# A change to a kernel

A Trainium2 kernel in raw Bass. Each change is traced through the code before it is run; then its result is given, and at the end why.

## The inputs

From the reference program:

~~~python
kernel_name = 'mk_perceiver_d4_seqx_r8_a4b21f'
~~~

The reference program's inputs, by name, type and shape:

~~~text
x: float32 [32, 64, 256]
ctx_1024: float32 [32, 128, 128]
mask_BxS2_bf1: bool [32, 128]
L0_xattn_Wq: float32 [256, 2048]
L0_xattn_Wk: float32 [128, 1024]
L0_xattn_Wv: float32 [128, 1024]
L0_xattn_Wo: float32 [2048, 256]
L0_attn_W_in: float32 [256, 256]
L0_attn_b_in: float32 [256]
L0_attn_W_gate: float32 [256, 256]
L0_attn_b_gate: float32 [256]
L0_attn_forget_lambda: float32 [256]
L0_ffn_wg: float32 [8, 256]
L0_ffn_gate_w: float32 [8, 256, 512]
L0_ffn_up_w: float32 [8, 256, 512]
L0_ffn_down_w: float32 [8, 512, 256]
L0_ffn_shared_gate_w: float32 [256, 512]
L0_ffn_shared_up_w: float32 [256, 512]
L0_ffn_shared_down_w: float32 [512, 256]
L1_xattn_Wq: float32 [256, 256]
L1_xattn_bq: float32 [256]
L1_xattn_Wk: float32 [128, 256]
L1_xattn_bk: float32 [256]
L1_xattn_Wv: float32 [128, 256]
L1_xattn_bv: float32 [256]
L1_xattn_Wkv_dca: float32 [128, 512]
L1_xattn_bkv_dca: float32 [512]
L1_xattn_qn_w: float32 [16]
L1_xattn_qn_b: float32 [16]
L1_xattn_kn_w: float32 [16]
L1_xattn_kn_b: float32 [16]
L1_xattn_kn_dca_w: float32 [16]
L1_xattn_kn_dca_b: float32 [16]
L1_xattn_Wo: float32 [256, 256]
L1_xattn_bo: float32 [256]
L1_attn_Wq: float32 [256, 256]
L1_attn_bq: float32 [256]
L1_attn_Wk: float32 [64, 256]
L1_attn_bk: float32 [64]
L1_attn_Wv: float32 [64, 256]
L1_attn_bv: float32 [64]
L1_attn_Wo: float32 [256, 256]
L1_attn_bo: float32 [256]
L1_ffn_W_r: float32 [8, 256]
L1_ffn_b_r: float32 [8]
L1_ffn_W1: float32 [1024, 256]
L1_ffn_b1: float32 [1024]
L1_ffn_W2: float32 [256, 1024]
L1_ffn_b2: float32 [256]
L1_ffn_A1: float32 [8, 8, 256]
L1_ffn_B1: float32 [8, 1024, 8]
L1_ffn_A2: float32 [8, 8, 1024]
L1_ffn_B2: float32 [8, 256, 8]
L2_xattn_Wq: float32 [256, 256]
L2_xattn_bq: float32 [256]
L2_xattn_Wk: float32 [128, 256]
L2_xattn_bk: float32 [256]
L2_xattn_Wv: float32 [128, 256]
L2_xattn_bv: float32 [256]
L2_xattn_Wkv_dca: float32 [128, 512]
L2_xattn_bkv_dca: float32 [512]
L2_xattn_qn_w: float32 [16]
L2_xattn_qn_b: float32 [16]
L2_xattn_kn_w: float32 [16]
L2_xattn_kn_b: float32 [16]
L2_xattn_kn_dca_w: float32 [16]
L2_xattn_kn_dca_b: float32 [16]
L2_xattn_Wo: float32 [256, 256]
L2_xattn_bo: float32 [256]
L2_attn_ln_w: float32 [256]
L2_attn_ln_b: float32 [256]
L2_attn_Wk: float32 [256, 256]
L2_attn_Wv: float32 [256, 256]
L2_attn_Wr: float32 [256, 256]
L2_attn_Wo: float32 [256, 256]
L2_attn_mix_k: float32 [256]
L2_attn_mix_v: float32 [256]
L2_attn_mix_r: float32 [256]
L2_attn_time_decay: float32 [256]
L2_attn_current_token_weight: float32 [256]
L2_ffn_w_gating: float32 [2, 256, 1024]
L2_ffn_w_linear: float32 [1024, 256]
L3_xattn_Wq: float32 [256, 256]
L3_xattn_bq: float32 [256]
L3_xattn_Wk: float32 [128, 256]
L3_xattn_bk: float32 [256]
L3_xattn_Wv: float32 [128, 256]
L3_xattn_bv: float32 [256]
L3_xattn_Wkv_dca: float32 [128, 512]
L3_xattn_bkv_dca: float32 [512]
L3_xattn_qn_w: float32 [16]
L3_xattn_qn_b: float32 [16]
L3_xattn_kn_w: float32 [16]
L3_xattn_kn_b: float32 [16]
L3_xattn_kn_dca_w: float32 [16]
L3_xattn_kn_dca_b: float32 [16]
L3_xattn_Wo: float32 [256, 256]
L3_xattn_bo: float32 [256]
L3_attn_W_in: float32 [1024, 256]
L3_attn_conv_w: float32 [512, 4]
L3_attn_conv_b: float32 [512]
L3_attn_W_x: float32 [160, 512]
L3_attn_W_dt: float32 [512, 128]
L3_attn_b_dt: float32 [512]
L3_attn_A_log: float32 [512, 16]
L3_attn_Dp: float32 [512]
L3_attn_W_out: float32 [256, 512]
L3_ffn_W1: float32 [7, 256, 256]
L3_ffn_Wg: float32 [7, 256, 256]
L3_ffn_W2: float32 [7, 256, 256]
L3_ffn_Ws1: float32 [256, 256]
L3_ffn_Wsg: float32 [256, 256]
L3_ffn_Ws2: float32 [256, 256]
L3_ffn_gate_w: float32 [256, 7]
L3_ffn_gate_b: float32 [7]
L3_ffn_biases: float32 [7]
~~~

## The kernel

This version passes the check below. Parts that the changes do not touch are left out, as marked.

~~~python
from contextlib import ExitStack
import numpy as np
import concourse.bass as bass
from concourse import mybir
ALU = mybir.AluOpType
ACT = mybir.ActivationFunctionType
AX = mybir.AxisListType.X
F32 = mybir.dt.float32
BF16 = mybir.dt.bfloat16
U8 = mybir.dt.uint8
I32 = mybir.dt.int32
ts = bass.ts
P = 128
B, S, D = 32, 64, 256
T = B * S
H2 = D // P
CH = 512
NCH = T // CH
# ... lines 19 to 36 left out
def semaphores(nc, ctx, prefix, names):
    made = {n: nc.alloc_semaphore(prefix + n) for n in names.split()}
    ctx.callback(lambda: (nc.clear_and_free_semaphores(list(made.values())), nc.all_engine_barrier()))
    return made
def sb(k, ctx, name, shape, dt=F32):
    return ctx.enter_context(k.nc.sbuf_tensor(k.prefix + name, shape, dt))
def ps(k, ctx, name, shape, dt=F32):
    return ctx.enter_context(k.nc.psum_tensor(k.prefix + name, shape, dt))
# ... lines 45 to 47 left out
def layer_norm(k, src, dst, prefetch=None):
# ... lines 49 to 52 left out
    with ExitStack() as ctx:
        sem = semaphores(nc, ctx, k.prefix, "mean centred square var log rstd normed")
        square = sb(k, ctx, "square", [P, 2, H2, CH])
        rstd = sb(k, ctx, "rstd", [P, 2, CH])
        p_mean = ps(k, ctx, "p_mean", [P, NCH, CH])
        p_var = ps(k, ctx, "p_var", [P, NCH, CH])
# ... lines 59 to 66 left out
        def _(pe):
            with pe.Fori(0, NCH) as c:
                for a in range(H2):
                    mm = pe.matmul(p_mean[:, c, :], k.mean_ones[:, :], src[:, a, ts(c, CH)], start=a == 0, stop=a == H2 - 1)
                mm.then_inc(sem["mean"], 1)
            for c in range(NCH):
                pe.wait_ge(sem["square"], c + 1)
                for a in range(H2):
                    mm = pe.matmul(p_var[:, c, :], k.mean_ones[:, :], square[:, c % 2, a, :], start=a == 0, stop=a == H2 - 1)
                mm.then_inc(sem["var"], 1)
            keep_warm(pe, k, p_mean[:, 0, :], 3)
        @block.vector
        def _(v):
            with v.Fori(0, NCH) as c:
                v.wait_ge(sem["mean"], c + 1)
                v.tensor_tensor(dst[:, :, ts(c, CH)], src[:, :, ts(c, CH)], bcast(p_mean[:, c, :], 1, H2),
                                ALU.subtract).then_inc(sem["centred"], 1)
            for c in range(NCH):
                v.wait_ge(sem["rstd"], c + 1)
                v.wait_ge(sem["centred"], c + 1)
                v.tensor_tensor(dst[:, :, ts(c, CH)], dst[:, :, ts(c, CH)], bcast(rstd[:, c % 2, :], 1, H2),
                                ALU.mult).then_inc(sem["normed"], 1)
        @block.scalar
        def _(act):
            act.preload_act_table_set("natural_log_exp_and_others")
            def squares(c):
                act.wait_ge(sem["centred"], c + 1)
                if c >= 2:
                    act.wait_ge(sem["var"], c - 1)
                act.activation(square[:, c % 2, :, :], dst[:, :, ts(c, CH)], ACT.Square).then_inc(sem["square"], 1)
            def inverse(c):
                act.wait_ge(sem["var"], c + 1)
                if c >= 2:
                    act.wait_ge(sem["normed"], c - 1)
                act.activation(rstd[:, c % 2, :], p_var[:, c, :], ACT.Ln, bias=k.eps5[:, 0:1]).then_inc(sem["log"], 1)
                act.wait_ge(sem["log"], c + 1)
                act.activation(rstd[:, c % 2, :], rstd[:, c % 2, :], ACT.Exp, scale=-0.5).then_inc(sem["rstd"], 1)
            squares(0)
            for c in range(1, NCH):
                squares(c)
                inverse(c - 1)
            inverse(NCH - 1)
class Norm:
# ... lines 110 to 115 stand in the diff
        if own:
            self.square, self.rstd, self.p_mean, self.p_var = own
            return
        self.square = sb(k, ctx, name + "_square", [P, 2, H2, CH])
        self.rstd = sb(k, ctx, name + "_rstd", [P, 2, CH])
        self.p_mean = ps(k, ctx, name + "_p_mean", [P, banks, CH])
        self.p_var = ps(k, ctx, name + "_p_var", [P, banks, CH])
    def mean(self, pe, c):
        if c >= self.banks:
            pe.wait_ge(self.sem["ln_centred"], c - self.banks + 1)
        for a in range(H2):
            mm = pe.matmul(self.p_mean[:, c % self.banks, :], self.k.mean_ones[:, :], self.src[:, a, ts(c, CH)], start=a == 0, stop=a == H2 - 1)
        mm.then_inc(self.sem["ln_mean"], 1)
    def var(self, pe, c):
        pe.wait_ge(self.sem["ln_square"], c + 1)
        if c >= self.banks:
            pe.wait_ge(self.sem["ln_log"], c - self.banks + 1)
        for a in range(H2):
            mm = pe.matmul(self.p_var[:, c % self.banks, :], self.k.mean_ones[:, :], self.square[:, c % 2, a, :], start=a == 0, stop=a == H2 - 1)
        mm.then_inc(self.sem["ln_var"], 1)
    def centre(self, v, c):
        v.wait_ge(self.sem["ln_mean"], c + 1)
        v.tensor_tensor(self.dst[:, :, ts(c % self.ring, CH)], self.src[:, :, ts(c, CH)], bcast(self.p_mean[:, c % self.banks, :], 1, H2),
                        ALU.subtract).then_inc(self.sem["ln_centred"], 1)
    def scale(self, v, c):
        v.wait_ge(self.sem["ln_rstd"], c + 1)
        v.wait_ge(self.sem["ln_centred"], c + 1)
        v.tensor_tensor(self.dst[:, :, ts(c % self.ring, CH)], self.dst[:, :, ts(c % self.ring, CH)], bcast(self.rstd[:, c % 2, :], 1, H2),
                        ALU.mult).then_inc(self.sem["ln_normed"], 1)
    def squares(self, act, c):
        act.wait_ge(self.sem["ln_centred"], c + 1)
        if c >= 2:
            act.wait_ge(self.sem["ln_var"], c - 1)
        act.activation(self.square[:, c % 2, :, :], self.dst[:, :, ts(c % self.ring, CH)], ACT.Square).then_inc(self.sem["ln_square"], 1)
    def inverse(self, act, c):
        act.wait_ge(self.sem["ln_var"], c + 1)
        if c >= 2:
            act.wait_ge(self.sem["ln_normed"], c - 1)
        act.activation(self.rstd[:, c % 2, :], self.p_var[:, c % self.banks, :], ACT.Ln, bias=self.k.eps5[:, 0:1]).then_inc(self.sem["ln_log"], 1)
        act.wait_ge(self.sem["ln_log"], c + 1)
        act.activation(self.rstd[:, c % 2, :], self.rstd[:, c % 2, :], ACT.Exp, scale=-0.5).then_inc(self.sem["ln_rstd"], 1)
class Logits:
    SEMS = " raw raw_copied logits"
    def __init__(self, k, ctx, sem, ln, w_r, slots, p_l):
        self.k, self.sem, self.ln, self.w_r, self.slots, self.p_l = k, sem, ln, w_r, slots, p_l
        self.flat = sb(k, ctx, "raw_logits", [P, 2, P])
    def products(self, pe, c):
        pe.wait_ge(self.ln.sem["ln_normed"], c + 1)
# ... lines 164 to 179 left out
def gated_scan(k):
    nc = k.nc
    RING = 3
    with ExitStack() as ctx:
        k.prefix = "gs_"
        sem = semaphores(nc, ctx, "gs_", "ln1 ln2 lam proj gates sig alpha asq fix logged beta drive gated scanned added" + Norm.SEMS)
# ... lines 186 to 193 left out
        ln = Norm(k, ctx, sem, k.x, k.h)
# ... lines 195 to 203 left out
        def _(pe):
            def project(c, n):
                u = 2 * c + n
                pe.wait_ge(sem["ln_normed"], c + 1)
# ... lines 208 to 213 left out
            ln.mean(pe, 0)
            ln.mean(pe, 1)
            ln.var(pe, 0)
            ln.mean(pe, 2)
            ln.var(pe, 1)
            ln.mean(pe, 3)
            pe.wait_ge(s_w, 32)
            project(0, 0)
            ln.var(pe, 2)
            project(0, 1)
            ln.var(pe, 3)
# ... lines 225 to 228 left out
            keep_warm(pe, k, ln.p_mean[:, 0, :], 3)
        @block.scalar
        def _(act):
# ... lines 232 to 244 left out
            def root(c):
                act.wait_ge(sem["asq"], c + 1)
                act.activation(flat(beta, c), flat(beta, c), ACT.Ln, scale=-1.0, bias=k.one_eps6[:, 0:1]).then_inc(sem["logged"], 1)
                act.wait_ge(sem["logged"], c + 1)
                act.activation(flat(beta, c), flat(beta, c), ACT.Exp, scale=0.5).then_inc(sem["beta"], 1)
            act.preload_act_table_set("natural_log_exp_and_others")
            act.activation(lam[:, 0, :], lam_in, ACT.Abs).then_inc(sem["ln1"], 1)
            act.wait_ge(sem["ln1"], 1)
            act.activation(lam[:, 1, :], lam[:, 0, :], ACT.Exp, scale=-1.0).then_inc(sem["ln1"], 1)
            act.wait_ge(sem["ln1"], 2)
            act.activation(lam[:, 2, :], lam[:, 1, :], ACT.Ln, bias=1.0).then_inc(sem["ln1"], 1)
            ln.squares(act, 0)
            ln.squares(act, 1)
            ln.inverse(act, 0)
            ln.squares(act, 2)
            ln.inverse(act, 1)
            ln.squares(act, 3)
            ln.inverse(act, 2)
            ln.inverse(act, 3)
            for half in range(NCH // 2):
                act.preload_act_table(ACT.Sigmoid)
                for c in (2 * half, 2 * half + 1):
                    gates(c)
                act.preload_act_table_set("natural_log_exp_and_others")
# ... lines 269 to 275 left out
        def _(v):
# ... lines 277 to 279 left out
            def square(c):
# ... lines 281 to 284 left out
            def scan(c):
# ... lines 286 to 292 left out
                v.tensor_tensor(k.x[:, :, ts(c, CH)], k.x[:, :, ts(c, CH)], hs[:, c, :, :], ALU.add).then_inc(sem["added"], 1)
            ln.centre(v, 0)
            ln.centre(v, 1)
            v.wait_ge(sem["ln1"], 3)
# ... lines 297 to 315 left out
def cross_attention_wide(k):
    nc = k.nc
    NH, NG = 16, 8
    scale = float(1.0 / np.sqrt(128.0))
    with ExitStack() as ctx:
# ... lines 321 to 384 left out
        sem = semaphores(nc, ctx, "xw_", "q_proj q_copied scored masked_scores maxed shifted exped summed recip normed turned "
                                         "masked mixed mixed_read out_proj added")
# ... lines 387 to 406 left out
        def _(pe):
            def project_q(i, first=False):
                for q in range(4):
                    if q >= 2:
                        pe.wait_ge(sem["q_copied"], 4 * i + q - 1)
                    elif q == 1 and not first:
                        pe.wait_ge(sem["added"], i - 1)
# ... lines 414 to 495 left out
        def _(v):
            def add_out(i):
                v.wait_ge(sem["out_proj"], i + 1)
                v.tensor_tensor(k.x[:, :, ts(i, P)], k.x[:, :, ts(i, P)], p_q[:, 1, 0:D].rearrange("p (o t) -> p o t", o=H2),
                                ALU.add).then_inc(sem["added"], 1)
# ... lines 501 to 579 left out
def sparse_experts(k, layer, E, I, top, biases):
# ... lines 581 to 587 left out
    with ExitStack() as ctx:
# ... lines 589 to 594 left out
        before = sb(k, ctx, "before", [P, P])
# ... lines 596 to 624 left out
        def shared_gate_up(pe, sem, p_g, p_u, c, m, first=0):
# ... lines 626 to 632 left out
        def shared_down(pe, sem, p_d, c, first=0):
            if c > first:
                pe.wait_ge(sem["added"], c - first)
# ... lines 636 to 649 left out
        def shared_add(v, sem, p_d, c, first=0):
            v.wait_ge(sem["down"], c - first + 1)
            v.tensor_tensor(k.x[:, :, ts(c, CH)], k.x[:, :, ts(c, CH)], p_d[:, :, :], ALU.add).then_inc(sem["added"], 1)
        k.prefix = f"{layer}r_"
        with ExitStack() as pre:
            sem = semaphores(nc, pre, k.prefix, "shifted exped step picked counted based numbered sorted listed lists turned copied reset gated upped silued hidden down added" + Norm.SEMS + Logits.SEMS)
# ... lines 656 to 688 left out
            ln = Norm(k, pre, sem, k.x, k.h, banks=2, own=(spare[:, 0:4 * CH].rearrange("p (u a c) -> p u a c", u=2, a=H2),
# ... lines 690 to 946 left out
        with ExitStack() as mid:
            sem = semaphores(nc, mid, k.prefix, "turned_x x_copied gated upped silued hidden turned_h h_copied down y_copied "
                                                "s_gated s_upped s_silued s_hidden s_down s_added")
            late = {n: sem["s_" + n] for n in "gated upped silued hidden down added".split()}
# ... lines 951 to 1073 left out
        sem = semaphores(nc, ctx, k.prefix, "scaled combined folded")
# ... lines 1075 to 1115 left out
class PackedNorm:
    STEPS = "mean copied spread centred square var log rstd spread2 normed"
    SEMS = "".join(f" pn_{n}" for n in STEPS.split())
    def __init__(self, k, ctx, sem, src, dst, p_stat, p_wide, pick, s_c):
        self.pick, self.s_c = pick, s_c
        self.k, self.src, self.dst, self.p_stat, self.p_wide = k, src, dst, p_stat, p_wide
        self.sem = {n: sem[f"pn_{n}"] for n in self.STEPS.split()}
        self.square = sb(k, ctx, "pn_square", [P, 2, H2, CH])
# ... lines 1124 to 1126 left out
    def means(self, pe):
# ... lines 1128 to 1130 left out
        mm.then_inc(self.sem["mean"], 1)
    def copied(self, act):
        act.wait_ge(self.sem["mean"], 1)
# ... lines 1134 to 1142 left out
    def centre(self, v, c):
        v.wait_ge(self.sem["spread"], c // 2 + 1)
        v.tensor_tensor(self.dst[:, :, ts(c, CH)], self.src[:, :, ts(c, CH)], bcast(self.p_wide[:, c % 2, :], 1, H2),
                        ALU.subtract).then_inc(self.sem["centred"], 1)
    def squares(self, act, c):
        act.wait_ge(self.sem["centred"], c + 1)
        if c >= 2:
            act.wait_ge(self.sem["var"], 1)
        act.activation(self.square[:, c % 2, :, :], self.dst[:, :, ts(c, CH)], ACT.Square).then_inc(self.sem["square"], 1)
    def variances(self, pe, pair):
        pe.wait_ge(self.sem["copied"], 1)
        pe.wait_ge(self.sem["square"], 2 * pair + 2)
# ... lines 1155 to 1157 left out
        mm.then_inc(self.sem["var"], 1)
    def inverse(self, act):
        act.wait_ge(self.sem["var"], 2)
        act.activation(self.stat[:, 1, :], self.p_stat, ACT.Ln, bias=self.k.eps5[:, 0:1]).then_inc(self.sem["log"], 1)
        act.wait_ge(self.sem["log"], 1)
        act.activation(self.stat[:, 1, :], self.stat[:, 1, :], ACT.Exp, scale=-0.5).then_inc(self.sem["rstd"], 1)
    def spread_inverse(self, pe, pair):
        pe.wait_ge(self.sem["rstd"], 1)
# ... lines 1166 to 1171 left out
    def scale(self, v, c):
        v.wait_ge(self.sem["spread2"], c // 2 + 1)
        v.wait_ge(self.sem["centred"], c + 1)
        v.tensor_tensor(self.dst[:, :, ts(c, CH)], self.dst[:, :, ts(c, CH)], bcast(self.p_wide[:, c % 2, :], 1, H2),
                        ALU.mult).then_inc(self.sem["normed"], 1)
def cross_attention_narrow(k, layer):
# ... lines 1178 to 1184 left out
    with ExitStack() as ctx:
        k.prefix = f"{layer}x_"
        sem = semaphores(nc, ctx, k.prefix, "projected_half merged_keys merged merged_bias merged_out copied projected biased squared tallied logged inverse widened scaled ready out_bias "
# ... lines 1188 to 1210 left out
        square = sb(k, ctx, "square", [P, 2, H2, CH])
# ... lines 1212 to 1230 left out
        ln = PackedNorm(k, ctx, sem, k.x, k.h, p_v[:, :], p_tw, pick, s_c)
# ... lines 1232 to 1266 left out
        def _(pe):
            def merge_keys():
# ... lines 1269 to 1273 left out
                pe.matmul(p_c.rearrange("p n o -> p (n o)"), k.centre[:, :], k.vec(L + "in_biases"), start=True, stop=True, skip_group_check=True).then_inc(sem["merged_bias"], 1)
# ... lines 1275 to 1280 left out
            def merge_out():
                pe.wait_ge(s_o, 32)
                pe.wait_ge(sem["logged"], 1)
# ... lines 1284 to 1317 left out
            def tally(i):
                pe.wait_ge(s_h, 48)
                pe.wait_ge(sem["squared"], i + 1)
                if i >= 1:
                    pe.wait_ge(sem["logged"], i)
# ... lines 1323 to 1330 left out
                pe.wait_ge(sem["inverse"], i + 1)
# ... lines 1332 to 1350 left out
            def values(n):
                if n >= 1:
                    pe.wait_ge(sem["v_copied"], n)
                else:
                    pe.wait_ge(ln.sem["rstd"], 1)
                    pe.wait_ge(s_o, 32)
                pe.wait_ge(sem["logged"], tallied_before(n + 2))
# ... lines 1358 to 1368 left out
            def mix(n):
# ... lines 1370 to 1372 left out
                if n >= 2:
                    pe.wait_ge(sem["added"], n // 2)
# ... lines 1375 to 1386 left out
            def step(n):
# ... lines 1388 to 1401 left out
                for i, part in units:
                    if part == 1:
                        if n >= 2:
                            pe.wait_ge(sem["v_copied"], n - 1)
                        else:
                            pe.wait_ge(ln.sem["rstd"], 1)
# ... lines 1408 to 1445 left out
        def _(act):
# ... lines 1447 to 1461 left out
            def squares(i):
                act.wait_ge(sem["biased"], i + 1)
                if i >= 2:
                    act.wait_ge(sem["tallied"], i - 1)
                act.activation(square[:, i % 2, :, :], biased[:, i % 2, :, :], ACT.Square).then_inc(sem["squared"], 1)
# ... lines 1467 to 1476 left out
            def inverse(i):
                act.wait_ge(sem["tallied"], i + 1)
                if i >= 2:
                    act.wait_ge(sem["widened"], i - 1)
                act.activation(rv[:, i % 2, :], variance(i), ACT.Ln, bias=k.eps6[:, 0:1]).then_inc(sem["logged"], 1)
                act.wait_ge(sem["logged"], i + 1)
                if UNITS[i][0] == QN:
                    j = act.activation(rv[:, i % 2, :], rv[:, i % 2, :], ACT.Exp, scale=-0.5)
                else:
                    act.wait_ge(s_h, 48)
                    for m, (s0, s1) in enumerate(SEG):
                        j = act.activation(rv[:, i % 2, s0:s1], rv[:, i % 2, s0:s1], ACT.Exp, bias=own_rows[:, m:m + 1], scale=-0.5)
                j.then_inc(sem["inverse"], 1)
            def own(n, rows):
                return vx[rows, n % 2, :, :, :].rearrange("p o (r j) (s d) -> p (o r) (j s) d", j=2, s=2)[:, :, 0:4:3, :]
            def step(n):
# ... lines 1493 to 1499 left out
                if within(n, 2, B + 2):
# ... lines 1501 to 1504 left out
                    act.copy(own(m, slice(0, P)), p_v[:, 0:D].rearrange("p (g j d) -> p g j d", j=2, d=HD)).then_inc(sem["v_main"], 1)
                    act.wait_ge(sem["v_main"], m + 1)
                    act.copy(own(m, slice(0, DCA)), p_v[0:DCA, D:2 * D].rearrange("p (g j d) -> p g j d", j=2, d=HD)).then_inc(sem["v_copied"], 1)
# ... lines 1508 to 1553 left out
        def _(v):
# ... lines 1555 to 1559 left out
            def step(n):
# ... lines 1561 to 1585 left out
                if n >= 5 and n % 2 == 1:
# ... lines 1587 to 1589 left out
                    v.tensor_tensor(k.x[:, :, ts(t, P)], k.x[:, :, ts(t, P)], p_y, ALU.add).then_inc(sem["added"], 1)
# ... lines 1591 to 1664 left out
def self_attention(k):
# ... lines 1666 to 1669 left out
    scale = float(1.0 / np.sqrt(W))
    with ExitStack() as ctx:
# ... lines 1672 to 1690 left out
        with ExitStack() as pre:
# ... lines 1692 to 1698 left out
            def _(pe):
                def values(half):
# ... lines 1701 to 1751 left out
        with ExitStack() as mid:
            sem = semaphores(nc, mid, k.prefix, "q_spread scored maxed shifted exped turned turned_read mixed mixed_read returned recip weighed")
# ... lines 1754 to 1765 left out
            def _(pe):
# ... lines 1767 to 1794 left out
                def turn_back(i):
                    pe.wait_ge(sem["mixed_read"], i + 1)
                    if i >= 1:
                        pe.wait_ge(sem["weighed"], i)
# ... lines 1799 to 1828 left out
            def _(v):
# ... lines 1830 to 1837 left out
                def weigh(i):
# ... lines 1839 to 1844 left out
                    part.then_inc(sem["weighed"], 1)
# ... lines 1846 to 1867 left out
        sem = semaphores(nc, ctx, k.prefix, "out_proj added")
# ... lines 1869 to 1872 left out
        def _(pe):
# ... lines 1874 to 1880 left out
            pe.wait_ge(sem["added"], 1)
            keep_warm(pe, k, p_y[:, 0, 0, :], 3)
        @block.vector
        def _(v):
            for o in range(H2):
                v.wait_ge(sem["out_proj"], o + 1)
                xv = k.x[:, o, :].rearrange("p (n c) -> p c n", c=4)
                v.scalar_tensor_tensor(out=xv, in0=p_y[:, o, :, :], scalar=bo[:, o:o + 1], in1=xv, op0=ALU.add, op1=ALU.add).then_inc(sem["added"], 1)
def lora_moe(k):
# ... lines 1890 to 1893 left out
    with ExitStack() as ctx:
# ... lines 1895 to 1932 left out
        with ExitStack() as pre:
            sem = semaphores(nc, pre, k.prefix, "cleared low low_copied shifted exped step picked turned routed selected weights_read rest_read" + Norm.SEMS + Logits.SEMS)
# ... lines 1935 to 1947 left out
            ln = Norm(k, pre, sem, k.x, k.h, own=(sb(k, pre, "square", [P, 2, H2, CH]), sb(k, pre, "rstd", [P, 2, CH]), p_n[:, 0:1, :], p_n[:, 1:2, :]))
# ... lines 1949 to 2012 left out
            def _(act):
# ... lines 2014 to 2023 left out
                act.preload_act_table_set("natural_log_exp_and_others")
                ln.squares(act, 0)
                ln.squares(act, 1)
                ln.inverse(act, 0)
                ln.squares(act, 2)
                ln.inverse(act, 1)
                ln.squares(act, 3)
# ... lines 2031 to 2051 left out
            def _(v):
# ... lines 2053 to 2057 left out
                ln.centre(v, 0)
                ln.centre(v, 1)
                ln.scale(v, 0)
                ln.centre(v, 2)
                ln.scale(v, 1)
                ln.centre(v, 3)
# ... lines 2064 to 2088 left out
        sem = semaphores(nc, ctx, k.prefix, "first second gelued weighed summed low2 out z2 outer added f8_step")
# ... lines 2090 to 2098 left out
        def _(pe):
# ... lines 2100 to 2103 left out
            for c in range(NCH):
# ... lines 2105 to 2113 left out
                def third(m):
                    for j in range(2):
                        pe.wait_ge(sem["weighed"], 2 * (n + m) + j + 1)
# ... lines 2117 to 2119 left out
                    if m == 0:
                        pe.wait_ge(sem["added"], c + 1)
# ... lines 2122 to 2139 left out
        def _(act):
            act.preload_act_table(ACT.Gelu_apprx_tanh)
            act.sem_inc(sem["gelued"], 4)
            with act.Fori(0, NCH) as c:
                n = M * c
                def gelu(m, j):
# ... lines 2146 to 2148 left out
                    act.activation(hh[:, m % 2, j, :], p_h[:, m % 2, :], ACT.Gelu_apprx_tanh, bias=bias1[:, m:m + 1]).then_inc(sem["gelued"], 1)
# ... lines 2150 to 2153 left out
        def _(v):
            v.sem_inc(sem["added"], 1)
            v.sem_inc(sem["summed"], 2)
            v.wait_ge(s_f8, 32)
            with v.Fori(0, NCH) as c:
                n = M * c
                for m in range(M):
# ... lines 2161 to 2165 left out
                    elif m == 4:
                        v.wait_ge(sem["f8_step"], 4 * c + 2)
                        v.tensor_tensor(f8_ex[:, :], raw, f8_mg[:, :], ALU.add).then_inc(sem["f8_step"], 1)
                    elif m == 6:
                        v.wait_ge(sem["f8_step"], 4 * c + 3)
                        v.tensor_tensor(k.f8_weights[:, ts(c, PART)], f8_ex[:, :], f8_mg[:, :], ALU.subtract).then_inc(sem["f8_step"], 1)
                    elif m == 7:
                        v.wait_ge(sem["f8_step"], 4 * c + 4)
                    for j in range(2):
                        v.wait_ge(sem["gelued"], 2 * (n + m) + j + 5)
                        v.tensor_tensor(hh[:, m % 2, j, :], hh[:, m % 2, j, :], wb[:, j, ts(c, CH)], ALU.mult).then_inc(sem["weighed"], 1)
                    v.wait_ge(sem["weighed"], 2 * (n + m) + 2)
# ... lines 2178 to 2182 left out
                v.tensor_tensor(k.x[:, :, ts(c, CH)], k.x[:, :, ts(c, CH)], p_y[:, :, :], ALU.add).then_inc(sem["added"], 1)
def time_mixing(k):
    nc = k.nc
    L = "L2_attn_"
    S1 = S + 1
    N = H2 * CH
    with ExitStack() as ctx:
# ... lines 2190 to 2196 stand in the diff
        yp = sb(k, ctx, "y", [P, 2, H2, BCH, S1])
        diff = sb(k, ctx, "diff", [P, 2, H2, CH])
        mx = sb(k, ctx, "mixed", [P, 3, H2, CH])
        kp = sb(k, ctx, "keys", [P, 2, H2, BCH, S1])
        vv = sb(k, ctx, "values", [P, 2, H2, CH])
# ... lines 2202 to 2207 left out
        run = sb(k, ctx, "sums", [P, 2, N + 1])
        fo = sb(k, ctx, "weighted", [P, 2, H2, CH])
        p_p = ps(k, ctx, "p_p", [P, H2, CH])
# ... lines 2211 to 2216 stand in the diff
        block = ctx.enter_context(nc.Block())
        def flat(ap):
            return ap.rearrange("p o t -> p (o t)")
# ... lines 2220 to 2231 left out
        def _(pe):
# ... lines 2233 to 2240 left out
            def mean2(c):
                pe.wait_ge(sem["ln_normed"], c + 1)
                ln2.mean(pe, c)
            def project_out(c):
                if c >= 1:
                    pe.wait_ge(sem["added"], c)
                for o in range(H2):
                    pe.matmul(p_y[:, o, :], k.ident[:, :], k.h[:, o, ts(c, CH)], start=True, stop=False, skip_group_check=True)
                pe.wait_ge(sem["fused"], c + 1)
# ... lines 2250 to 2253 left out
            ln1.mean(pe, 0)
            ln1.mean(pe, 1)
            ln1.var(pe, 0)
            mean2(0)
            ln1.var(pe, 1)
            ln2.var(pe, 0)
            mean2(1)
            ln2.var(pe, 1)
            ln1.mean(pe, 2)
# ... lines 2263 to 2274 stand in the diff
                    mean2(c + 2)
                    ln2.var(pe, c + 2)
                project_out(c)
        @block.scalar
        def _(act):
# ... lines 2280 to 2287 left out
            def keep(c, n):
                for o in range(H2):
# ... lines 2290 to 2292 left out
                    elif n == 1:
                        if c >= 2:
                            act.wait_ge(sem["weighed"], 2 * (c - 1))
# ... lines 2296 to 2299 left out
            def gate(c):
                act.preload_act_table(ACT.Sigmoid)
                keep(c, 2)
                act.preload_act_table_set("natural_log_exp_and_others")
# ... lines 2304 to 2311 left out
            act.preload_act_table_set("natural_log_exp_and_others")
            act.activation(dec[:, 0, :], k.vec(L + "time_decay"), ACT.Exp).then_inc(sem["decay"], 1)
            ln1.squares(act, 0)
            ln1.squares(act, 1)
            ln1.inverse(act, 0)
            ln1.inverse(act, 1)
            ln2.squares(act, 0)
            ln2.squares(act, 1)
# ... lines 2320 to 2326 left out
            for c in range(NCH):
                if c + 2 < NCH:
                    ln1.squares(act, c + 2)
                if c == 0:
                    act.wait_ge(sem["constant"], 1)
                elif c + 1 < NCH:
# ... lines 2333 to 2335 left out
                    affine(c + 1)
                exponential(c, 1)
                exponential(c, 2)
# ... lines 2339 to 2347 stand in the diff
                act.activation(expo[2], expo[2], ACT.Exp, scale=-1.0).then_inc(sem["inverse"], 1)
                if c + 2 < NCH:
                    ln2.squares(act, c + 2)
# ... lines 2351 to 2358 left out
        def _(v):
# ... lines 2360 to 2373 left out
            def add(c):
                v.wait_ge(sem["out"], c + 1)
                v.tensor_tensor(k.x[:, :, ts(c, CH)], k.x[:, :, ts(c, CH)], p_y[:, :, :], ALU.add).then_inc(sem["added"], 1)
            ln1.centre(v, 0)
            ln1.centre(v, 1)
# ... lines 2379 to 2383 left out
            ln1.scale(v, 0)
            v.wait_ge(sem["constant"], 3)
            v.memset(dcol[:, :, :, 0:1], NEG).then_inc(sem["constant"], 1)
            ln2.centre(v, 0)
            ln1.scale(v, 1)
            ln2.centre(v, 1)
# ... lines 2390 to 2393 left out
            for c in range(NCH):
                if c + 2 < NCH:
                    ln1.centre(v, c + 2)
# ... lines 2397 to 2399 left out
                v.tensor_tensor_scan(mt[:, :, :, :].rearrange("p o b t -> p (o b t)"), dcol[:, :, :, :].rearrange("p o b t -> p (o b t)"),
                                     kp[:, c % 2, :, :, :].rearrange("p o b t -> p (o b t)"), 0.0, ALU.add, ALU.max).then_inc(sem["scanned"], 1)
                if 1 <= c < NCH - 1:
# ... lines 2403 to 2408 stand in the diff
                                               in1=mt[:, o, :, 0:S], op0=ALU.add, op1=ALU.max)
                i.then_inc(sem["joined"], 1)
                v.wait_ge(sem["joined"], c + 1)
# ... lines 2412 to 2417 left out
                v.tensor_tensor(prod[:, 0, :], expo[1], flat(vv[:, c % 2, :, :]), ALU.mult).then_inc(sem["weighed"], 1)
                v.tensor_tensor_scan(run[:, 1, 1:N + 1], expo[0], expo[1], 0.0, ALU.mult, ALU.add).then_inc(sem["den"], 1)
                if c + 2 < NCH:
                    ln1.scale(v, c + 2)
                v.wait_ge(sem["weighed"], 2 * c + 1)
# ... lines 2423 to 2425 left out
                v.tensor_tensor(prod[:, 1, :], expo[3], flat(vv[:, c % 2, :, :]), ALU.mult).then_inc(sem["weighed"], 1)
                v.wait_ge(sem["den"], c + 1)
                v.wait_ge(sem["num"], c + 1)
                v.tensor_tensor(expo[0], expo[2], run[:, 0, 0:N], ALU.mult).then_inc(sem["values"], 1)
                v.tensor_tensor(expo[2], expo[2], run[:, 1, 0:N], ALU.mult).then_inc(sem["values"], 1)
                v.wait_ge(sem["values"], 4 * c + 2)
# ... lines 2432 to 2437 stand in the diff
                if c >= 1:
                    add(c - 1)
                v.wait_ge(sem["kept"], H2 * (3 * c + 3))
                v.wait_ge(sem["values"], 4 * c + 3)
                v.tensor_tensor(expo[0], expo[0], flat(rr[:, c % 2, :, :]), ALU.mult).then_inc(sem["values"], 1)
                v.wait_ge(sem["inverse"], c + 1)
                v.wait_ge(sem["values"], 4 * c + 4)
                if c >= 2:
                    v.wait_ge(sem["out"], c - 1)
                v.tensor_tensor(flat(fo[:, c % 2, :, :]), expo[0], expo[2], ALU.mult).then_inc(sem["fused"], 1)
            add(NCH - 1)
def gated_fp8(k):
    nc = k.nc
# ... lines 2451 to 2456 stand in the diff
    with ExitStack() as ctx:
        k.stage += 1
        k.prefix = "f8_"
        sem = semaphores(nc, ctx, k.prefix, "h_exponent h_magic h_moved h_rounded proj copied gelued product exponent magic moved rounded out unloaded residual" + Norm.SEMS)
# ... lines 2461 to 2469 left out
        mg = sb(k, ctx, "magic", [P, 2, CH], BF16)
        mv = sb(k, ctx, "moved", [P, 2, CH])
        aq = sb(k, ctx, "act", [P, LAG + 1, 2, CH], BF16)
# ... lines 2473 to 2479 stand in the diff
            def project(m):
                c = m // M
                pe.wait_ge(sem["h_rounded"], c + 1)
# ... lines 2483 to 2489 left out
            def down(n):
# ... lines 2491 to 2496 left out
                    for o in range(H2):
                        mm = pe.matmul(p_y[:, o, :], wlq[:, m, ts(o, P)], aq[:, n % (LAG + 1), j, :], start=m == 0, stop=m == M - 1, skip_group_check=True)
# ... lines 2499 to 2513 stand in the diff
                    project(2 * n + 1)
            keep_warm(pe, k, ln.p_mean[:, 0, :], 2)
        @block.scalar
        def _(act):
# ... lines 2518 to 2532 stand in the diff
                if m >= 2:
                    act.wait_ge(sem["gelued"], m - 1)
                act.copy(gb[:, m % 2, :], p_g[:, m % 2, 0, :]).then_inc(sem["copied"], 1)
                act.copy(ub[:, n % 2, m % 2, :], p_g[:, m % 2, 1, :]).then_inc(sem["copied"], 1)
                act.wait_ge(sem["copied"], 2 * m + 1)
                act.activation(ge[:, n % 2, m % 2, :], gb[:, m % 2, :], ACT.Gelu_apprx_tanh).then_inc(sem["gelued"], 1)
# ... lines 2539 to 2545 stand in the diff
                v.tensor_scalar(hx[:, :, :].bitcast(I32), h.bitcast(I32), 0x7F800000, None, ALU.bitwise_and).then_inc(sem["h_exponent"], 1)
                v.wait_ge(sem["h_exponent"], c + 1)
                if c >= 1:
                    v.wait_ge(sem["h_rounded"], c)
                v.tensor_scalar(hm[:, :, :], hx[:, :, :], FP8_MIN_NORMAL, FP8_MAGIC, ALU.max, ALU.mult).then_inc(sem["h_magic"], 1)
                v.wait_ge(sem["h_magic"], c + 1)
                v.tensor_tensor(hv[:, :, :], h, hm[:, :, :], ALU.add).then_inc(sem["h_moved"], 1)
                v.wait_ge(sem["h_moved"], c + 1)
                v.tensor_tensor(hq[:, :, ts(c, CH)], hv[:, :, :], hm[:, :, :], ALU.subtract).then_inc(sem["h_rounded"], 1)
# ... lines 2555 to 2573 left out
            def unload(c):
                v.wait_ge(sem["out"], PAIRS * c + PAIRS)
                if c >= 1:
                    v.wait_ge(sem["residual"], c)
# ... lines 2578 to 2599 stand in the diff
BC_ROWS = [(m, s) for part in range(4) for m in "BC" for s in range(4 * part, 4 * part + 4) if m == "C" or s not in B_ON_TENSOR]
BC_PARTS = [0] + [sum(s < 4 * part for _, s in BC_ROWS) for part in range(1, 5)]
def state_space(k):
# ... lines 2603 to 2605 left out
    CT = CH // 2
    NC2 = T // CT
    RING, QUARTER = 4, 4
# ... lines 2609 to 2614 left out
    with ExitStack() as ctx:
# ... lines 2616 to 2632 left out
        rows = nc.dram_tensor("ss_bc_rows", (NC2, 2 * N, CT), F32, kind="Internal").ap()
# ... lines 2634 to 2641 left out
        with ExitStack() as pre:
            sem = semaphores(nc, pre, k.prefix, "zeroed xp xp_read tap convolved xc zp z ranked dt_copied bc_copied turned turn_copied stepped "
                                                "soft1 soft2 soft3 step_read delta negated" + Norm.SEMS)
            spare = bcs[:, PARTS[1]:, :].rearrange("p r t -> p (r t)")
            square = spare[:, 0:2 * H2 * CH].rearrange("p (u a t) -> p u a t", u=2, a=H2)
            w_in = spare[:, 2 * H2 * CH:4 * H2 * CH].rearrange("p (a o) -> p a o", a=H2)
            rstd = spare[:, 4 * H2 * CH:5 * H2 * CH].rearrange("p (u t) -> p u t", u=2)
# ... lines 2649 to 2657 left out
            ln = Norm(k, pre, sem, k.x, k.h, own=(square, rstd, ps(k, pre, "p_mean", [P, 1, CH]), ps(k, pre, "p_var", [P, 1, CH])))
# ... lines 2659 to 2663 left out
            def _(sp):
# ... lines 2665 to 2676 left out
                sp.wait_ge(sem["ln_var"], NCH)
                load_bc(sp, 0, 1)
                sp.wait_ge(sem["ln_normed"], NCH)
# ... lines 2680 to 2684 left out
            def _(pe):
                def convolution(c):
                    pe.wait_ge(sem["ln_normed"], c + 1)
# ... lines 2688 to 2726 left out
                ln.mean(pe, 0)
                ln.mean(pe, 1)
                ln.var(pe, 0)
                pe.wait_ge(s_in, 16)
                convolution(0)
                ln.var(pe, 1)
                gate(0)
                pe.wait_ge(s_w, 64)
                for c in range(1, NCH):
                    convolution(c)
                    rank(c - 1)
                    if c + 1 < NCH:
                        ln.mean(pe, c + 1)
                    steps(c - 1)
                    turn(c - 1)
                    if c + 1 < NCH:
                        ln.var(pe, c + 1)
# ... lines 2744 to 2819 left out
            def _(v):
# ... lines 2821 to 2833 left out
                def join(c):
                    v.wait_ge(sem["soft3"], c + 1)
                    v.wait_ge(sem["step_read"], E4 * c + E4)
                    v.tensor_tensor(delta[:, :, ts(c, CH)], delta[:, :, ts(c, CH)], soft[:, :, :], ALU.add).then_inc(sem["delta"], 1)
# ... lines 2838 to 2857 left out
        sem = semaphores(nc, ctx, k.prefix, "decayed driven_g driven_t input starts scanned weighed_v weighed_g summed gated out added "
                                            "turned turn_copied diagonal")
        RING_W, LAG = 5, 2
        u = sb(k, ctx, "u", [P, 2, E4, CT])
        uT = sb(k, ctx, "uT", [P, 2, 2, CH])
        more = sb(k, ctx, "weighed", [P, RING_W - RING, E4 * CT])
        drive = [k.h[:, a, ts(b, E4 * CT)] for a in range(H2) for b in range(2)]
        weighed = [k.ctxT[:, ts(a, E4 * CT)] for a in range(RING)] + [more[:, a, :] for a in range(RING_W - RING)]
# ... lines 2866 to 2898 left out
        def _(pe):
            def project_out(c):
                pe.wait_ge(sem["gated"], c + 1)
                if c >= 1:
                    pe.wait_ge(sem["added"], c)
# ... lines 2904 to 3025 left out
        def _(v):
# ... lines 3027 to 3029 left out
            def add_out(c):
                v.wait_ge(sem["out"], c + 1)
                v.tensor_tensor(k.x[:, :, ts(c, CT)], k.x[:, :, ts(c, CT)], p_o[:, :, :], ALU.add).then_inc(sem["added"], 1)
            for n in range(TOTAL):
# ... lines 3034 to 3042 left out
                if s in on_gpsimd:
                    if n >= RING_W:
                        v.wait_ge(sem["summed"], n - RING_W + 1)
                    v.tensor_tensor_scan(weighed[n % RING_W], factor, term, 0.0, ALU.mult, ALU.add).then_inc(sem["scanned"], 1)
# ... lines 3047 to 3060 left out
def build(nc, dram, out):
# ... lines 3062 to 3064 left out
    ctx = ExitStack()
    with ctx:
# ... lines 3067 to 3073 left out
        k.centre = sb(k, ctx, "centre", [P, P])
# ... lines 3075 to 3085 left out
        with nc.Block() as block:
            @block.sync
            def _(sp):
# ... lines 3089 to 3092 left out
                sp.dma_start(k.centre[:, :], dram["centre"]).then_inc(s_in, 16)
# ... lines 3094 to 3256 left out
~~~

## The check

Each version is built for the chip and then run in the instruction-level simulator with its race detector on. The run must end, and the outputs must be finite and agree with the reference within bounds. A version can fail by a data race, a semaphore race, a deadlock, NaN or inf, wrong values, a read of memory that it has not written, or a refusal by the build. The simulator fills memory that was never written with NaN and refuses most reads of bytes that still belong to an earlier tile.

## Change 1, to the kernel above

~~~diff
--- before.py
+++ after.py
@@ -110,6 +110,7 @@
     STEPS = "mean centred square var log rstd normed"
     SEMS = "".join(f" ln_{n}" for n in STEPS.split())
     SEMS2 = "".join(f" lm_{n}" for n in STEPS.split())
+    SEMS3 = "".join(f" nx_{n}" for n in STEPS.split())
     def __init__(self, k, ctx, sem, src, dst, banks=1, name="ln", own=None):
         self.k, self.src, self.dst, self.banks, self.ring = k, src, dst, banks, dst.shape[2] // CH
         self.sem = {f"ln_{n}": sem[f"{name}_{n}"] for n in self.STEPS.split()}
@@ -2190,7 +2191,7 @@
         k.stage += 1
         k.prefix = "tm_"
         sem = semaphores(nc, ctx, k.prefix, "pad affine diff mixed proj kept decay constant joined shifts exps scanned den num "
-                                            "values weighed ln_in logged inverse fused out added" + Norm.SEMS + Norm.SEMS2)
+                                            "values weighed ln_in logged inverse fused out added" + Norm.SEMS + Norm.SEMS2 + Norm.SEMS3)
         s_w = nc.alloc_semaphore("tm_weights_loaded")
         w = sb(k, ctx, "w", [P, 4, H2, D])
         y0 = sb(k, ctx, "y0", [P, H2, 2 * CH])
@@ -2211,6 +2212,7 @@
         p_y = ps(k, ctx, "p_y", [P, H2, CH])
         ln1 = Norm(k, ctx, sem, k.x, k.h)
         ln2 = Norm(k, ctx, sem, k.h, y0, name="lm")
+        following = Norm(k, ctx, sem, k.x, k.h, name="nx", own=(ln1.square, ln1.rstd, ln1.p_mean, ln1.p_var))
         mixes = [k.vec(L + n) for n in ("mix_k", "mix_v", "mix_r")]
         ln_w, ln_b = k.vec(L + "ln_w"), k.vec(L + "ln_b")
         cur = k.vec(L + "current_token_weight")
@@ -2263,12 +2265,23 @@
             pe.wait_ge(s_w, 64)
             for n in range(3):
                 project(0, n)
+            def follow_mean(c):
+                pe.wait_ge(sem["added"], c + 1)
+                pe.wait_ge(sem["ln_centred"], NCH)
+                following.mean(pe, c)
+            def follow_var(c):
+                pe.wait_ge(sem["ln_log"], NCH)
+                following.var(pe, c)
             for c in range(NCH):
+                if c >= 2:
+                    follow_mean(c - 2)
                 if c + 2 < NCH:
                     ln1.var(pe, c + 2)
                 if c + 1 < NCH:
                     for n in range(3):
                         project(c + 1, n)
+                if c >= 2:
+                    follow_var(c - 2)
                 if c + 3 < NCH:
                     ln1.mean(pe, c + 3)
                 if c + 2 < NCH:
@@ -2339,9 +2352,15 @@
                 if c + 2 < NCH:
                     ln1.inverse(act, c + 2)
                 exponential(c, 3)
+                if c >= 2:
+                    act.wait_ge(sem["ln_var"], NCH)
+                    following.squares(act, c - 2)
                 if c + 1 < NCH:
                     keep(c + 1, 0)
                     keep(c + 1, 1)
+                if c >= 2:
+                    act.wait_ge(sem["ln_normed"], NCH)
+                    following.inverse(act, c - 2)
                 act.wait_ge(sem["ln_in"], c + 1)
                 act.activation(expo[2], expo[2], ACT.Ln).then_inc(sem["logged"], 1)
                 act.wait_ge(sem["logged"], c + 1)
@@ -2403,6 +2422,8 @@
                     ln2.scale(v, c + 1)
                 v.wait_ge(sem["scanned"], c + 1)
                 v.tensor_tensor(tok(expo[0]), prev, now, ALU.subtract).then_inc(sem["shifts"], 1)
+                if c >= 2:
+                    following.centre(v, c - 2)
                 v.tensor_tensor(tok(expo[1]), keys(c), now, ALU.subtract).then_inc(sem["shifts"], 1)
                 for o in range(H2):
                     i = v.scalar_tensor_tensor(out=latest[:, ts(o, CH)].rearrange("p (b t) -> p b t", t=S), in0=kp[:, c % 2, o, :, 1:S1], scalar=cur[:, o:o + 1],
@@ -2432,6 +2453,8 @@
                 v.tensor_tensor(expo[2], expo[2], expo[3], ALU.add).then_inc(sem["ln_in"], 1)
                 v.wait_ge(sem["weighed"], 2 * c + 2)
                 v.tensor_tensor(expo[0], expo[0], prod[:, 1, :], ALU.add).then_inc(sem["values"], 1)
+                if c >= 2:
+                    following.scale(v, c - 2)
                 if c + 2 < NCH:
                     v.wait_ge(sem["affine"], c + 1)
                     ln2.centre(v, c + 2)
@@ -2451,6 +2474,7 @@
     F = 1024
     M = F // P
     PAIRS = M // 2
+    DONE = 2
     NP, LAG = PAIRS * NCH, 2
     wq = k.f8_weights[:, 0:4096].rearrange("p (n a f) -> p n a f", n=2, a=H2)
     wlq = k.f8_weights[:, 4096:6144].rearrange("p (m d) -> p m d", m=M)
@@ -2473,7 +2497,7 @@
         yb = sb(k, ctx, "out", [P, H2, CH], BF16)
         p_g = ps(k, ctx, "p_g", [P, 2, 2, CH])
         p_y = ps(k, ctx, "p_y", [P, H2, CH])
-        ln = Norm(k, ctx, sem, k.x, k.h)
+        ln = Norm(k, ctx, sem, k.x[:, :, DONE * CH:], k.h[:, :, DONE * CH:])
         block = ctx.enter_context(nc.Block())
         @block.tensor
         def _(pe):
@@ -2499,15 +2523,11 @@
                 mm.then_inc(sem["out"], 1)
             ln.mean(pe, 0)
             ln.mean(pe, 1)
-            ln.var(pe, 0)
-            ln.var(pe, 1)
-            ln.mean(pe, 2)
-            ln.mean(pe, 3)
-            ln.var(pe, 2)
-            ln.var(pe, 3)
             for n in range(NP + LAG):
                 if n < NP:
                     project(2 * n)
+                if 1 <= n < 3:
+                    ln.var(pe, n - 1)
                 if n >= LAG:
                     down(n - LAG)
                 if n < NP:
@@ -2518,15 +2538,14 @@
             act.preload_act_table_set("natural_log_exp_and_others")
             ln.squares(act, 0)
             ln.squares(act, 1)
-            ln.inverse(act, 0)
-            ln.inverse(act, 1)
-            ln.squares(act, 2)
-            ln.squares(act, 3)
-            ln.inverse(act, 2)
-            ln.inverse(act, 3)
             act.preload_act_table(ACT.Gelu_apprx_tanh)
             for m in range(2 * NP):
                 n = m // 2
+                if m == 8:
+                    act.preload_act_table_set("natural_log_exp_and_others")
+                    ln.inverse(act, 0)
+                    ln.inverse(act, 1)
+                    act.preload_act_table(ACT.Gelu_apprx_tanh)
                 act.wait_ge(sem["proj"], m + 1)
                 if n >= 2:
                     act.wait_ge(sem["product"], n - 1)
@@ -2539,7 +2558,8 @@
         @block.vector
         def _(v):
             def move_h(c):
-                v.wait_ge(sem["ln_normed"], c + 1)
+                if c >= DONE:
+                    v.wait_ge(sem["ln_normed"], c - DONE + 1)
                 if c >= 1:
                     v.wait_ge(sem["h_magic"], c)
                 h = k.h[:, :, ts(c, CH)]
@@ -2578,22 +2598,18 @@
                 v.tensor_copy(yb[:, :, :], p_y[:, :, :]).then_inc(sem["unloaded"], 1)
                 v.wait_ge(sem["unloaded"], c + 1)
                 v.tensor_tensor(k.x[:, :, ts(c, CH)], k.x[:, :, ts(c, CH)], yb[:, :, :], ALU.add).then_inc(sem["residual"], 1)
+            move_h(0)
             ln.centre(v, 0)
             ln.centre(v, 1)
-            ln.scale(v, 0)
-            move_h(0)
-            ln.scale(v, 1)
-            ln.centre(v, 2)
-            ln.centre(v, 3)
             move_h(1)
             for n in range(NP + LAG):
                 if n < NP:
                     round_pair(n)
-                if n == 0:
-                    ln.scale(v, 2)
-                    ln.scale(v, 3)
-                elif n in (1, 2):
-                    move_h(n + 1)
+                if n == 4:
+                    ln.scale(v, 0)
+                    ln.scale(v, 1)
+                elif n in (5, 6):
+                    move_h(n - 3)
                 if n >= LAG and (n - LAG) % PAIRS == PAIRS - 1:
                     unload(n // PAIRS - 1 if n < NP else NCH - 1)
 B_ON_TENSOR = (1, 4, 7, 10, 14)
~~~

### Trace

1. Hunks in order.
- `SEMS3` adds eight `nx_` semaphore names.
- `time_mixing` allocates them.
- `following` is a third `Norm`, from k.x to k.h, on ln1's square, rstd, p_mean and p_var, banks=1.
- PE gets `follow_mean(c-2)` and `follow_var(c-2)`.
- ACT gets `following.squares` and `following.inverse`.
- Vector gets `following.centre` after the first `shifts` and `following.scale` before `ln2.centre`.
- `gated_fp8` gets `DONE = 2`, and `ln` now covers columns 1024 to 2047.
- PE there keeps two means up front and moves `ln.var(0)` and `ln.var(1)` into the loop at n=1 and n=2.
- ACT moves both `ln.inverse` calls to m==8.
- Vector runs `move_h(0)` first, scales at n=4, and calls `move_h(2)` and `move_h(3)` at n=5 and 6.

2. Names. `self.sem = {f"ln_{n}": sem[f"{name}_{n}"]}` with name="nx" reads the `nx_` keys, and SEMS3 supplies all eight. The printed list for `time_mixing` is about 47 names against the 256 on the core, of which some are reserved, and each stage frees the names it got from `semaphores`. No new PSUM: p_p 2, p_y 2, ln1 2 and ln2 2 make 8 banks, and `following` borrows.

3. Does `following.mean(0)` overwrite p_mean while ln1 still needs it? At PE c=2 it waits `added` >= 1 and `ln_centred` >= 4. Vector makes ln1.centre(2) at c=0 and ln1.centre(3) at c=1, so the value 4 arrives during vector trip 1. ln1.mean(3) was issued at PE c=0. At c=3, following.mean(1) also waits nx_centred >= 1 because 1 >= banks. The bank is ordered.

4. k.x and k.h. add(0) runs in vector trip 1 and increments `added` to 1 after `out` >= 1; project_out(0) had by then read k.h chunk 0. In trip 2, following.centre(0) waits nx_mean >= 1, which follows `added` >= 1, so its read of k.x chunk 0 is ordered through PE, and its write to k.h chunk 0 comes after project_out(0). ln2's reads of chunk 0 ended before y0 was used. Chunk 1 in trip 3 has the same shape with `added` >= 2.

5. square, rstd and p_var. following.squares(0) waits `ln_var` >= 4, so the last PE read of slot 0, by ln1.var(2), is over. following.inverse(0) waits `ln_normed` >= 4, reached at vector trip 1, so rstd slot 0 is free. follow_var waits `ln_log` >= 4, from ln1.inverse(3) in ACT trip 1; following.var(1) waits nx_log >= 1 too.

6. Can `time_mixing` lock? Trip c=2: PE follow_mean(0) needs add(0), which is vector trip 1, ahead of fused=2 that PE already needed for project_out(1). Vector centre(0) then meets ACT squares(0). PE project(3, n) may need keep(3,0) and keep(3,1), which ACT issues after squares(0) and before inverse(0). keep(3,1) waits `weighed` >= 4, reached in vector trip 1. follow_var(0) then serves inverse(0), and vector's scale(0) follows. For c=3, follow_mean(1) waits `added` >= 2, issued after scale(0). The mixing lines are left out, but in trips 0 and 1 they must precede ln2.centre(c+2), since mean2(c+2) sits behind project(c+1) on PE. No cycle shows.

7. `gated_fp8` slices. k.x[:, :, 1024:] has third extent 1024, so ring = 1024/512 = 2; chunks 0 and 1 address global chunks 2 and 3 in both src and dst. `move_h(c)` for c=2 waits ln_normed >= 1 and for c=3 waits >= 2. move_h(0) and move_h(1) have no wait, relying on k.h filled in the previous stage; the stage call order is in lines left out.

8. `gated_fp8` start. PE: ln.mean(0), then ln.mean(1), which waits ln_centred >= 1. Vector: move_h(0) raises h_rounded to 1, centre(0) waits ln_mean 1, centre(1) waits ln_mean 2. Both complete. ACT: squares(0) and squares(1) need ln_centred 1 and 2, so ln_square reaches 2. ACT then enters its m loop.

9. PE loop. M=8, PAIRS=4, NP=16, LAG=2.
- n=0: project(0), project(1).
- n=1: project(2), then ln.var(0): waits ln_square >= 1, met; banks=1 and c=0, so no log wait. project(3).
- n=2: project(4), then `if 1 <= n < 3: ln.var(pe, n - 1)`, that is ln.var(1).

10. Does ln.var(1) have a wait that the new place breaks? `if c >= self.banks: pe.wait_ge(self.sem["ln_log"], c - self.banks + 1)`. The constructor call `Norm(k, ctx, sem, k.x[:, :, DONE * CH:], k.h[:, :, DONE * CH:])` leaves banks=1. With c=1 this is a wait for ln_log >= 1. Only ln.inverse(0) on ACT increments it, through the Ln activation.

11. When does ACT reach ln.inverse(0)? It is inside `if m == 8:`, after the bodies of m=0 to 7. Each body has `act.wait_ge(sem["proj"], m + 1)`; body m=7 needs proj >= 8. With PE stopped in n=2 after project(4), five projections have been issued: m=0 to 4. The increment inside `project` is left out, but ACT reads p_g slot m % 2 on `proj` >= m + 1, which fits one per m. ACT passes m=4 at proj 5 and stops at m=5, waiting for proj >= 6. project(5) is behind ln.var(1) on the PE stream.

12. Could another engine free it? Vector does not increment ln_log or proj. In the old order ln.inverse(0) preceded the m loop on ACT, so the log wait was met; the move to m==8 took it behind projections 5, 6 and 7. The sequencer does not skip a wait, and the reorder window of TensorE only pulls weight loads ahead. The cycle is: PE waits ln_log >= 1, ACT waits proj >= 6.

13. Remaining places. Vector ln.scale(0) at n=4 would wait ln_rstd, also never raised. rstd and square slots 0 and 1 are distinct for two chunks, with no reuse. The ACT table is switched to natural-log before the inverses and back to Gelu after them, so the functions would be right.

14. Weighing. The `time_mixing` accesses looked riskiest, but each is closed by a wait. The single p_var bank makes ln.var(1) depend on ln.inverse(0), which sits after projections that PE issues later. This holds on every schedule and is met in `gated_fp8` with no race printed before it. The forecast is a hang.

Verdict before the run: it deadlocks (chance of passing: 3 in 100).

### Result

The version deadlocked.

~~~text
DeadlockException: Deadlock detected!
simulate(): machine quiescent with 21 timeline(s) still parked — deadlock:
  Core 0: ACT waits for PE, PE waits for ACT.
  The program has branches, so an instruction said to be still to come may never run.
  Core 0: ACT is stuck at I-17382 (EventSemaphore, just before kernel.py:2554): f8_proj (Sem140) is 5 and must be >= 6. PE I-17106 (Matmult, kernel.py:2511) would add 1, but comes 10 instructions after I-17094, where PE is stuck; 26 more instructions would add to it.
  Core 0: PE is stuck at I-17094 (Matmult, kernel.py:135): f8_ln_log (Sem155) is 0 and must be >= 1. ACT I-17403 (Activation, kernel.py:155) would add 1, but comes 13 instructions after I-17382, where ACT is stuck; 1 more instruction would add to it.
  Core 0: DVE is stuck at I-17627 (EventSemaphore, just before ker
~~~

## Trying a fix

Steps 10 and 11 found it: PE (f8_ln_log 0, needs 1) holds ln.var(1) ahead of project(5), while ACT (f8_proj 5, needs 6) has ln.inverse(0) at m == 8. The second variance must follow project(7) and precede project(10); n == 4 supplies that.

~~~diff
--- before.py
+++ after.py
@@ -2527,6 +2527,6 @@
                 if n < NP:
                     project(2 * n)
-                if 1 <= n < 3:
-                    ln.var(pe, n - 1)
+                if n in (1, 4):
+                    ln.var(pe, n // 4)
                 if n >= LAG:
                     down(n - LAG)
~~~

At n == 4 PE has issued project(0) to project(8), so ACT can finish m=7 and raise ln_log. Then ln.var(1) feeds inverse(1), and project(9) follows. Vector's round_pair(4) waits at most for that. The risk lies in left-out waits: project(8) should need only the copies of m=6, its slot's last user. Values or races of the later scales and move_h calls, hidden by the lock, may still fail, but their waits look complete. Chance of passing: 88 in 100.

The patched version passed the check.

The run confirms, in the simulator and not on a chip, that `ln.var(1)` at n == 4 cures the fault and that the later scales and `move_h` calls are clean there. It adds no wait. It gives up only the n == 2 place, so the second variance comes two turns later. "must ... precede project(10)" rests, like the forecast's slot wait, on left-out lines of `project`: likely, not shown.

## Why change 1 failed

The rule comes from the code and the message: each engine runs its own stream in order, so two waits whose producers stand behind each other cannot be met. `banks=1` asks for `ln_log` before `ln.var(1)`; until the change, `ln.inverse(act, 0)` ahead of the m loop supplied it. A chip would hang too (not run); the Trainium skill's page on debugging hangs names unsatisfiable semaphore waits as a cause.

The trace in hindsight. The verdict before the run was right, and by the real cause. Steps 10 and 11 decided it: the `ln_log` wait in `ln.var(1)` against `if m == 8:`.

Step 1 is false: "eight `nx_` semaphore names"; `STEPS` has seven. Step 2 repeats it, "SEMS3 supplies all eight", and its "about 47 names" is 22 + 3 × 7 = 43. Step 10's "Only ln.inverse(0) on ACT increments it" is too strong: `ln.inverse(1)` adds to `ln_log` too, the message's "1 more instruction", but it comes after `ln.inverse(0)`. None of this touches the verdict.

Step 11 inferred one `proj` increment per m from unprinted lines of `project`; the message bears it out, with 5 reached and 1 + 26 to come, 32 in all. Steps 6 and 7 rested on left-out lines. The patched version keeps the `time_mixing` part and the unguarded `move_h(0)` and `move_h(1)`, so those doubts close for the simulator.

To carry over. When a normalisation's steps are moved into a pipelined loop on two engines, recount every wait that a reused buffer adds, such as `ln_log` in `var(1)`, and check that its producer does not stand behind work that the waiting engine issues later.
